# A change to a kernel

A Trainium2 kernel in raw Bass. Each change is traced through the code before it is run; then its result is given, and at the end why.

## The inputs

The reference program's inputs, by name, type and shape:

~~~text
L0_attn_hidden_states: float32 [4, 512, 512]
L0_attn_attention_mask: int32 [2, 1024]
L0_attn_ln_g: float32 [512]
L0_attn_ln_b: float32 [512]
L0_attn_Wq: float32 [512, 512]
L0_attn_bq: float32 [512]
L0_attn_Wqa: float32 [512, 512]
L0_attn_bqa: float32 [512]
L0_attn_Wk: float32 [512, 512]
L0_attn_bk: float32 [512]
L0_attn_Wka: float32 [512, 512]
L0_attn_bka: float32 [512]
L0_attn_Wv: float32 [512, 512]
L0_attn_bv: float32 [512]
L0_ffn_gate_w: int32 [2048, 512]
L0_ffn_gate_scale: float32 [2048]
L0_ffn_up_w: int32 [2048, 512]
L0_ffn_up_scale: float32 [2048]
L0_ffn_down_w: int32 [512, 2048]
L0_ffn_down_scale: float32 [512]
L1_attn_Wq: float32 [512, 2048]
L1_attn_Wk: float32 [512, 2048]
L1_attn_Wv: float32 [512, 2048]
L1_attn_Wz: float32 [512, 2048]
L1_attn_Wa: float32 [512, 16]
L1_attn_Wb: float32 [512, 16]
L1_attn_conv_q_w: float32 [2048, 4]
L1_attn_conv_k_w: float32 [2048, 4]
L1_attn_conv_v_w: float32 [2048, 4]
L1_attn_norm_w: float32 [2048]
L1_attn_Wout: float32 [2048, 512]
L1_ffn_Wg: float32 [8, 512, 512]
L1_ffn_Wu: float32 [8, 512, 512]
L1_ffn_Wd: float32 [8, 512, 512]
L1_ffn_Wr: float32 [512, 8]
L1_ffn_temperature: float32 [1]
~~~

## The kernel

This version passes the check below. Parts that the changes do not touch are left out, as marked.

~~~python
import math
from contextlib import ExitStack, contextmanager
import numpy as np
import concourse.bass as bass
from concourse import mybir
F32 = mybir.dt.float32
F32R = mybir.dt.float32r
I32 = mybir.dt.int32
ALU = mybir.AluOpType
ACT = mybir.ActivationFunctionType
AX = mybir.AxisListType
P = 128
BATCH, SEQ, HID = 4, 512, 512
TOK = BATCH * SEQ
KC = HID // P
NTT = TOK // P
TPB = SEQ // P
# ... lines 18 to 27 left out
def product(pe, out, left, right, first=True, last=True):
    n = len(left)
    for k in range(n):
# ... lines 31 to 33 left out
        done = pe.matmul(out, ll, rh, start=False, stop=last and k == n - 1)
# ... lines 35 to 44 left out
def wait_apart(eng, sem, value):
    eng.wait_ge(sem, value)
    if not isinstance(value, int):
        eng.nop(nofuse=True)
class Chain:
    def __init__(self, eng, sem, base=0, apart=False):
        self.eng, self.sem, self.n, self.base, self.apart = eng, sem, 0, base, apart
    def link(self, ins):
        ins.then_inc(self.sem, 1)
        self.n += 1
        (wait_apart if self.apart else type(self.eng).wait_ge)(self.eng, self.sem, self.base + self.n)
# ... lines 56 to 59 left out
class Norm(Part):
    def __init__(self, nc, ctx, name, mem, rows=None, banks=None, normalise=True, rms=None, store=None):
        sem = Sems(nc, name)
        self.mem, self.normalise, self.turn, self.rms, self.store = mem, normalise, banks is not None, rms, store
# ... lines 64 to 68 left out
        if rms:
# ... lines 70 to 72 left out
            self.s_root = sem("root")
            self.s_res = sem("res")
# ... lines 75 to 81 left out
        self.s_turn = sem("turn")
# ... lines 83 to 87 left out
    def load(self, sp, g):
        for t in range(TPB):
            sp.dma_start(self.res[t], self.saved[:, bass.ds((g * TPB + t) * HID, HID)]).then_inc(self.s_res, 16)
# ... lines 91 to 93 left out
    def sync(self, sp):
# ... lines 95 to 98 left out
        if self.store is not None:
# ... lines 100 to 104 left out
            sp.wait_ge(self.s_store, 16 * BATCH)
    def statistics(self, dve, g):
        if self.rms:
            wait_apart(dve, self.s_res, (g + 1) * (16 * TPB))
            for t in range(TPB):
                dve.scalar_tensor_tensor(self.row(g, t), self.row(g, t), self.ms[:, bass.ds(g * TPB + t, 1)],
                                         self.res[t], op0=ALU.mult, op1=ALU.add).then_inc(self.s_sum, 1)
# ... lines 112 to 118 left out
        dve.tensor_scalar(self.std[:, :], self.mv[:, :, 1], LN_EPS, None, ALU.add).then_inc(self.s_var, 1)
# ... lines 120 to 127 left out
    def vector(self, dve):
        dve.sem_inc(self.s_lo, TPB)
        if self.rms:
            dve.tensor_reduce(self.ms[:, :], self.ssum.rearrange("p (j h) -> p j h", h=HEADS), AX.X,
                              ALU.add).then_inc(self.s_ms, 1)
            dve.wait_ge(self.s_ms, 1)
            dve.tensor_scalar(self.ms[:, :], self.ms[:, :], 1.0 / (HEADS * HDIM), RMS_EPS,
                              ALU.mult, ALU.add).then_inc(self.s_ms, 1)
# ... lines 136 to 146 left out
        with dve.Fori(0, BATCH - 1) as g:
# ... lines 148 to 156 left out
        for t in range(TPB):
            remainder(BATCH - 1, t)
# ... lines 159 to 163 left out
    def root(self, pool, g):
        wait_apart(pool, self.s_var, g + 1)
        pool.tensor_tensor(self.rstd[:, :], self.std[:, :], self.mem["minus_half"][:, 0:TPB],
                           ALU.pow).then_inc(self.s_std, 1)
    def gpsimd(self, pool):
# ... lines 169 to 172 left out
        if self.normalise:
            with pool.Fori(0, BATCH) as g:
                self.root(pool, g)
    def scalar(self, act):
        if self.turn:
            with act.Fori(0, BATCH) as g:
# ... lines 179 to 184 left out
    def tensor(self, pe):
        if self.turn:
            with pe.Fori(0, BATCH) as g:
# ... lines 188 to 195 left out
def gated_units(nc, name, mem, w_gate, w_up, w_down, units, before, name_after, scales=None, expert_weight=None,
                store=None):
    x_tok, xT_hi, xT_lo = mem["x_tok"], mem["xT_hi"], mem["xT_lo"]
    quantised = scales is not None
    with phase(nc) as ctx:
        sem = Sems(nc, name)
        def sb(what, shape, dt=F32):
            return ctx.enter_context(nc.sbuf_tensor(f"{name}_{what}", shape, dt))
        def bank(what):
            return ctx.enter_context(nc.psum_tensor(f"{name}_{what}", [P, 512], F32))
# ... lines 206 to 220 left out
        G = [bank(f"G{r}") for r in range(2)]
        U = [bank(f"U{r}") for r in range(2)]
        D = [bank(f"D{r}") for r in range(TPB)]
# ... lines 224 to 232 left out
        s_hhi = sem("hhi")
        s_hlo = sem("hlo")
# ... lines 235 to 241 left out
        after = Norm(nc, ctx, name_after, mem, store=store)
        NB = 2
        CH = FPU * BATCH
        def rotated(eng, before, body):
            before()
            with eng.Fori(0, units // 2 - 1) as i:
                body(i, False)
            body(units // 2 - 1, True)
        def weight_split_hi(act, pair, u, p):
            for m in range(3):
                if quantised:
                    act.wait_ge(s_deq, u * 3 + (m + 1))
                elif m == 0:
                    act.wait_ge(s_raw[p], pair * 48 + 48)
                act.activation(w_hi[p][m][:, :], flat[p][m], ACT.Copy).then_inc(s_whi, 1)
        with nc.Block() as block:
            @block.sync
            def _(sp):
                if quantised:
                    for t, src in ((scale_gate, scales[0]), (scale_up, scales[1]), (scale_down, scales[2])):
                        sp.dma_start(t[:, :], src).then_inc(s_const, 16)
                def load(u, p):
                    for m, w in enumerate((w_gate, w_up, w_down)):
                        src = w[u, :, :] if isinstance(u, int) else w[bass.ds(u, 1), :, :].rearrange("a p n -> (a p) n")
                        sp.dma_start(raw[p][m][:, :], src).then_inc(s_raw[p], 16)
# ... lines 267 to 273 left out
                with sp.Fori(1, units // 2) as i:
# ... lines 275 to 279 left out
            def _(pe):
                for part in ahead:
                    part.tensor(pe)
                pe.sem_inc(s_ahead, 1)
                pe.sem_inc(s_d, 2 * TPB)
                def gate_up(u, t, p):
# ... lines 286 to 288 left out
                    for f in range(FPU):
# ... lines 290 to 292 left out
                        for m, (out, done) in enumerate(((G, s_g), (U, s_u))):
# ... lines 294 to 296 left out
                            product(pe, out[f][:, :], left, right).then_inc(done, 1)
                def down(u, t, p):
                    s = u * BATCH + t
                    pe.wait_ge(s_hlo, s * FPU + 2 + FPU)
                    for tt in range(TPB):
                        pe.wait_ge(s_acc, s * TPB + (tt + 1))
                        at = slice(tt * P, (tt + 1) * P)
                        left = [(in_hi[t % 2][:, f, at], in_lo[t % 2][:, f, at]) for f in range(FPU)]
# ... lines 305 to 307 left out
                def body(i, last):
                    steps = [(2 * i + p, t, p) for p in range(2) for t in range(BATCH)]
                    for n, step in enumerate(steps):
# ... lines 311 to 314 left out
                        down(*step)
                rotated(pe, lambda: gate_up(0, 0, 0), body)
            @block.scalar
            def _(act):
# ... lines 319 to 326 left out
                def step(u, t, p):
                    for f in range(FPU):
                        r = u * CH + (t * FPU + f)
                        act.wait_ge(s_g, r + 1)
                        wait_apart(act, s_h, r + 1)
                        if quantised:
                            sc = scale_gate[:, bass.ds(u * FPU + f, 1)]
                            act.activation(gated[f][:, :], G[f][:, :], ACT.Silu, scale=sc).then_inc(s_silu, 1)
                        else:
                            act.activation(gated[f][:, :], G[f][:, :], ACT.Silu).then_inc(s_silu, 1)
                        act.wait_ge(s_h, r + 3)
                        act.wait_ge(s_d, (u * BATCH + t) * TPB + TPB)
                        act.activation(in_hi[t % 2][:, f, :], inner[f][:, :], ACT.Copy).then_inc(s_hhi, 1)
                def body(i, last):
                    for p in range(2):
                        for t in range(BATCH):
                            step(2 * i + p, t, p)
                            if t == 1 and not (last and p):
                                act.wait_ge(s_d, (2 * i + p) * (BATCH * TPB) + 2 * TPB)
# ... lines 346 to 348 left out
            def _(pool):
                pool.sem_inc(s_hlo, 2)
# ... lines 351 to 358 left out
                def body(i, last):
                    for p in range(2):
                        for t in range(BATCH):
                            for f in range(FPU):
                                r = (2 * i + p) * CH + (t * FPU + f)
                                pool.wait_ge(s_hhi, r + 1)
                                pool.tensor_tensor(in_lo[t % 2][:, f, :], inner[f][:, :],
                                                   f32(in_hi[t % 2][:, f, :]), ALU.subtract).then_inc(s_hlo, 1)
                            if t == 1 and not (last and p):
                                weight_split_lo(2 * i + p + 1, 1 - p)
                            if last and p and t:
                                after.root(pool, t - 1)
                    if last:
                        after.root(pool, BATCH - 1)
                rotated(pool, lambda: None, body)
            @block.vector
            def _(dve):
                dve.sem_inc(s_h, NB)
                dve.sem_inc(s_acc, TPB)
                def dequantise(pair, p):
                    dve.wait_ge(s_raw[p], pair * 48 + 48)
# ... lines 380 to 382 left out
                    for f in range(FPU):
                        last = dve.scalar_tensor_tensor(flat[p][2][:, f * HID:(f + 1) * HID],
                                                        raw[p][2][:, f * HID:(f + 1) * HID], 128.0,
                                                        scale_down[:, :], op0=ALU.subtract, op1=ALU.mult)
                    last.then_inc(s_deq, 1)
                def inner_chunks(u, t, p):
                    for f in range(FPU):
# ... lines 390 to 392 left out
                        dve.wait_ge(s_hlo, r + 1)
                        if quantised:
                            ins = dve.scalar_tensor_tensor(inner[f][:, :], U[f][:, :],
                                                           scale_up[:, bass.ds(u * FPU + f, 1)], gated[f][:, :],
                                                           op0=ALU.mult, op1=ALU.mult)
                        else:
                            ins = dve.tensor_tensor(inner[f][:, :], U[f][:, :], gated[f][:, :], ALU.mult)
                        ins.then_inc(s_h, 1)
                def add(u, t, p, e):
                    for tt in range(TPB):
                        s = (u * BATCH + t) * TPB + tt
# ... lines 404 to 407 left out
                        if expert_weight is None:
                            ins = dve.tensor_tensor(row, D[tt][:, :], row, ALU.add)
                        else:
                            ins = dve.scalar_tensor_tensor(row, D[tt][:, :],
                                                           expert_weight[:, bass.ds(e + j * EXPERTS, 1)], row,
                                                           op0=ALU.mult, op1=ALU.add)
# ... lines 414 to 419 left out
                def rows_done(u, t):
                    dve.wait_ge(s_acc, (u * BATCH + t) * TPB + 2 * TPB)
                    after.rows_done(dve, t)
                def body(i, last):
                    steps = [(2 * i + p, t, p) for p in range(2) for t in range(BATCH)]
                    for n, (u, t, p) in enumerate(steps):
# ... lines 426 to 433 left out
                        add(u, t, p, i)
                    if last:
                        rows_done(u, BATCH - 1)
                rotated(dve, lambda: inner_chunks(0, 0, 0), body)
def until(eng, sem, value):
    if not isinstance(value, int) or value > 0:
        eng.wait_ge(sem, value)
def pooled_attention(nc, mem, x, w, biases):
    x_tok, ident = mem["x_tok"], mem["ident"]
    NAMES = ("q", "qa", "k", "ka", "v")
    SCALE = 1.0 / math.sqrt(HID)
    with phase(nc) as ctx:
        sem = Sems(nc, "pool")
        def sb(what, shape, dt=F32):
            return ctx.enter_context(nc.sbuf_tensor(f"pool_{what}", shape, dt))
        w_hi = {n: sb(f"w{n}_hi", [P, KC, HID], F32R) for n in NAMES}
        w_lo = {n: sb(f"w{n}_lo", [P, KC, HID], F32R) for n in NAMES}
        h_hi, h_lo = sb("h_hi", [P, KC, SEQ], F32R), sb("h_lo", [P, KC, SEQ], F32R)
        m_hi, m_lo = sb("m_hi", [P, KC, SEQ], F32R), sb("m_lo", [P, KC, SEQ], F32R)
        xn = sb("xn", [P, TPB, HID])
        hf = [sb(f"hf{j}", [P, SEQ]) for j in range(2)]
# ... lines 455 to 461 stand in the diff
        stats, mv = sb("stats", [P, TPB, 6]), sb("mv", [P, TPB, 2])
        var, rstd = sb("var", [P, TPB]), sb("rstd", [P, TPB])
        stats2, mv2 = sb("stats2", [P, TPB, 6]), sb("mv2", [P, TPB, 2])
        var2, rstd2 = sb("var2", [P, TPB]), sb("rstd2", [P, TPB])
        banks = [ctx.enter_context(nc.psum_tensor(f"pool_bank{j}", [P, SEQ], F32)) for j in range(4)]
        turned = [ctx.enter_context(nc.psum_tensor(f"pool_turned{j}", [P, TPB, P], F32)) for j in range(2)]
        back = [ctx.enter_context(nc.psum_tensor(f"pool_back{j}", [P, HID], F32)) for j in range(2)]
        G_, B_, BQ, BQA, BK, BKA, BV = (lambda k, n=n: col[:, n * KC + k:n * KC + k + 1] for n in range(7))
        staging = {"q": qf, "k": kf, "qa": mixed, "v": vf, "ka": res}
        ORDER = ("q", "k", "qa", "v", "ka")
# ... lines 472 to 478 left out
        s_ones = sem("ones")
        s_n1 = sem("n1")
        s_r1 = sem("r1")
        s_t = sem("t")
        s_hf = sem("hf")
        s_hhi, s_hlo = sem("hhi"), sem("hlo")
        s_mm = sem("mm")
# ... lines 486 to 511 stand in the diff
                view = x_tok[:, :].rearrange("p (j n) -> p j n", n=HID)
                def row(b):
                    sp.dma_start(view[:, b * TPB:(b + 1) * TPB, :],
                                 x[b, :, :].rearrange("(j p) n -> p j n", p=P)).then_inc(s_x, 16)
                    sp.wait_ge(s_x, (b + 1) * 16)
# ... lines 517 to 523 left out
                for b in range(1, BATCH):
                    row(b)
            @block.tensor
            def _(pe):
                def weights_ready(n):
                    at = ORDER.index(n)
                    pe.wait_ge(s_wlo_p if at % 2 else s_wlo_d, at // 2 + 1)
                def chunks(kind, b, rh, rl):
                    for m in range(KC):
                        at = place(kind, b, m)
                        until(pe, s_ev, at - 3)
                        product(pe, banks[m][:, :],
                                [(w_hi[kind][:, k, m * P:(m + 1) * P], w_lo[kind][:, k, m * P:(m + 1) * P])
                                 for k in range(KC)],
                                [(rh[:, k, :], rl[:, k, :]) for k in range(KC)]).then_inc(s_mm, 1)
                def turn(b):
                    pe.wait_ge(s_n1, b * N1 + N1)
                    for k in range(KC):
                        until(pe, s_hf, b * KC + (k - 1))
# ... lines 543 to 583 stand in the diff
                for n, c in ((0, 3), (1, 5)):
                    act.activation(scaled[:, n * KC:(n + 1) * KC], col[:, c * KC:(c + 1) * KC], ACT.Copy,
                                   scale=SCALE).then_inc(s_scaled, 1)
                act.wait_ge(s_scaled, 2)
                def split_hi(n):
                    act.wait_ge(s_raw[n], 16)
                    act.activation(w_hi[n][:, :, :], staging[n][:, :, :], ACT.Copy).then_inc(s_whi, 1)
                def bank(kind, b, m):
                    act.wait_ge(s_mm, place(kind, b, m) + 1)
                    return banks[m][:, :]
                def turn(b, first=False):
                    for k in range(KC):
                        act.wait_ge(s_t, b * KC + (k + 1))
                        until(act, s_hlo, b * KC + (k - 1))
                        act.activation(hf[k % 2][:, :], turned[k % 2][:, :, :].rearrange("p a b -> p (a b)"),
                                       ACT.Identity, bias=B_(k), scale=G_(k)).then_inc(s_hf, 1)
                        act.wait_ge(s_hf, b * KC + (k + 1))
# ... lines 601 to 652 stand in the diff
                def weight_lo(at):
                    n = ORDER[at]
                    pool.wait_ge(s_whi, at + 1)
                    pool.tensor_tensor(w_lo[n][:, :, :], staging[n][:, :, :], f32(w_hi[n][:, :, :]),
                                       ALU.subtract).then_inc(s_wlo_p, 1)
                def split_lo(hi_sem, lo_sem, hi, lo, src, b):
                    for m in range(KC):
                        pool.wait_ge(hi_sem, b * KC + (m + 1))
                        pool.tensor_tensor(lo[:, m, :], src(m), f32(hi[:, m, :]), ALU.subtract).then_inc(lo_sem, 1)
# ... lines 662 to 688 stand in the diff
                        x_tok[:, bass.ds(b * (TPB * HID) + t * HID, HID)]
                def weight_lo(at):
                    n = ORDER[at]
                    dve.wait_ge(s_whi, at + 1)
                    dve.tensor_tensor(w_lo[n][:, :, :], staging[n][:, :, :], f32(w_hi[n][:, :, :]),
                                      ALU.subtract).then_inc(s_wlo_d, 1)
                def first_norm(b, first=False):
                    wait_apart(dve, s_x, b * 16 + 16)
                    at = b * N1
                    for t in range(TPB):
                        dve.bn_stats(stats[:, t, :], row(b, t)).then_inc(s_n1, 1)
                    for t in range(TPB):
                        wait_apart(dve, s_n1, at + (t + 1))
                        dve.bn_aggr(mv[:, t, :], stats[:, t, :]).then_inc(s_n1, 1)
                    for t in range(TPB):
                        dve.wait_ge(s_n1, at + (TPB + t + 1))
                        dve.tensor_scalar(var[:, t:t + 1], mv[:, t, 1:2], LN_EPS, None, ALU.add).then_inc(s_n1, 1)
                    dve.wait_ge(s_r1, b + 1)
                    if not first:
                        dve.wait_ge(s_t, b * KC)
# ... lines 709 to 733 stand in the diff
                        dve.wait_ge(s_b, b * TPB + (t + 1))
                        dve.tensor_tensor(row(b, t), row(b, t), back[t % 2][:, :], ALU.add).then_inc(s_add, 1)
                        wait_apart(dve, s_add, b * TPB + (t + 3))
                        dve.bn_stats(stats2[:, t, :], row(b, t)).then_inc(s_n2, 1)
                    for t in range(TPB):
                        wait_apart(dve, s_n2, at + (t + 1))
                        dve.bn_aggr(mv2[:, t, :], stats2[:, t, :]).then_inc(s_n2, 1)
                    for t in range(TPB):
                        dve.wait_ge(s_n2, at + (TPB + t + 1))
                        dve.tensor_scalar(var2[:, t:t + 1], mv2[:, t, 1:2], LN_EPS, None, ALU.add).then_inc(s_n2, 1)
                    dve.wait_ge(s_r2, b + 1)
                    for t in range(TPB):
                        dve.tensor_scalar(row(b, t), row(b, t), mv2[:, t, 0:1], rstd2[:, t:t + 1],
                                          ALU.subtract, ALU.mult).then_inc(s_n2, 1)
                def prologue():
                    dve.memset(ones[:, :], 1.0).then_inc(s_ones, 1)
                    dve.wait_ge(s_ones, 1)
# ... lines 751 to 766 stand in the diff
        self.mem, self.w, self.n, self.n_tok = mem, w, n, n_tok
        self.by_token, self.by_feature = by_token, by_feature
        (self.w_hi, self.w_lo), (self.w_f, self.rows) = parts, plain
        self.prod, self.turned = banks
        self.s_w, self.s_hi, self.s_lo = sem("w"), sem("hi"), sem("lo")
        self.s_p = sem("p")
# ... lines 773 to 775 left out
        self.s_out = sem("out")
# ... lines 777 to 784 left out
    def sync(self, sp):
        if self.by_feature is not None:
            with sp.Fori(0, BATCH) as b:
                wait_apart(sp, self.s_r, b + 1)
                sp.dma_start(self.by_feature[:, bass.ds(b * SEQ, SEQ)], self.rows[0:self.n, :]).then_inc(self.s_out, 16)
            sp.wait_ge(self.s_out, 16 * BATCH)
    def vector(self, dve):
        n = self.n_tok
        with dve.Fori(0, BATCH) as b:
# ... lines 794 to 796 left out
        dve.wait_ge(self.s_c, BATCH)
        if self.by_feature is not None:
            dve.wait_ge(self.s_out, 16 * BATCH)
    def scalar(self, act):
        for b in range(BATCH):
            act.wait_ge(self.s_p, b + 1)
            if b:
                act.wait_ge(self.s_t, b)
                if self.by_feature is not None:
                    act.wait_ge(self.s_out, 16 * b)
            act.activation(self.rows, self.prod, ACT.Copy).then_inc(self.s_r, 1)
    def tensor(self, pe):
        xT_hi, xT_lo = self.mem["xT_hi"], self.mem["xT_lo"]
        pe.wait_ge(self.s_lo, 1)
        for b in range(BATCH):
# ... lines 812 to 823 left out
        pe.wait_ge(self.s_c, BATCH)
def lagged_attention(nc, mem, w_heads, w_out, conv, norm_w, tables, band, lag_a, lag_b, saved, before):
# ... lines 826 to 828 left out
    STEPS = HEADS * BATCH
    CONV = LAGS
    SPLIT_AT = {1: (0, 1), 2: (2, 3), 3: (4,)}
    with phase(nc) as ctx:
        sem = Sems(nc, "lag")
        def sb(what, shape, dt=F32):
            return ctx.enter_context(nc.sbuf_tensor(f"lag_{what}", shape, dt))
        def bank(what, shape=(P, SEQ)):
            return ctx.enter_context(nc.psum_tensor(f"lag_{what}", list(shape), F32))
# ... lines 838 to 860 left out
        ones = sb("ones", [P, 1])
        ssum = mem["ssum"]
        A, B = bank("A"), bank("B")
        scores = bank("scores", (P, TPB, 256))
        NORM_AT = 160
        VT, O = bank("VT"), bank("O")
        OP = [bank(f"OP{j}") for j in range(2)]
# ... lines 868 to 884 left out
        s_n2 = sem("n2")
        s_rn = sem("rn")
        s_b = sem("b")
        s_gate = sem("gate")
        s_p1 = sem("p1")
        s_p2 = sem("p2")
# ... lines 891 to 896 left out
        def slots(eng, task):
            def slot(i, c):
                steps = []
                for lag in range(4):
                    ok = not isinstance(i, int) or 0 <= 8 * i + c - lag < STEPS
                    steps.append(Step(i, c - lag) if ok else None)
                task(*steps)
            for c in range(3):
                slot(0, c)
            with eng.Fori(0, STEPS // 8 - 1) as i:
                for c in range(3, 11):
                    slot(i, c)
            for c in range(3, 11):
                slot(STEPS // 8 - 1, c)
        class Step:
            def __init__(self, i, c):
                if not isinstance(i, int):
                    self.s, self.head = i * 8 + c, i * 2 + c // BATCH
                else:
                    self.s, self.head = 8 * i + c, 2 * i + c // BATCH
                self.b, self.buf, self.wbuf = c % BATCH, c % 2, (c // BATCH) % 2
                self.known = isinstance(i, int)
            def past(self, eng, sem_, per=1, back=1):
                until(eng, sem_, (self.s - (back - 1)) * per)
            def past_apart(self, eng, sem_):
                self.past(eng, sem_)
                if not self.known:
                    eng.nop(nofuse=True)
            def now(self, eng, sem_, per=1, part=None):
                eng.wait_ge(sem_, self.s * per + (per if part is None else part))
        def next_head(st):
            return not st.known or st.head + 1 < HEADS
        def at(t, col):
            return t[:, bass.ds(col, 1)]
        with nc.Block() as block:
            @block.sync
            def _(sp):
                def load(head):
                    one = slice(head, head + 1) if isinstance(head, int) else bass.ds(head, 1)
# ... lines 936 to 941 left out
                for t, src in ((cos_sin[:, :, :].rearrange("p a n -> p (a n)"), tables), (band_t[:, :], band),
                               (conv_t[:, :], conv), (norm_t[:, :], norm_w)):
                    sp.dma_start(t, src).then_inc(s_const, 16)
# ... lines 945 to 947 left out
                def task(f, l1, l2, l3):
                    if f:
# ... lines 950 to 954 left out
                        src = lag_b[slice(row, row + 1) if isinstance(row, int) else bass.ds(row, 1),
                                    f.b * SEQ:(f.b + 1) * SEQ]
                        sp.dma_start(b_row[:, 0:SEQ], src.to_broadcast([P, SEQ])).then_inc(s_b, 16)
# ... lines 958 to 967 left out
            def _(pe):
                def projection(st, n, out, done):
                    cols = slice(st.b * SEQ, (st.b + 1) * SEQ)
                    product(pe, out[:, :],
                            [(w_hi[st.wbuf][:, n, k, :], w_lo[st.wbuf][:, n, k, :]) for k in range(KC)],
                            [(xT_hi[:, k, cols], xT_lo[:, k, cols]) for k in range(KC)]).then_inc(done, 1)
# ... lines 974 to 979 left out
                def task(f, l1, l2, l3):
# ... lines 981 to 988 left out
                    if l2:
                        l2.now(pe, s_p2)
# ... lines 991 to 1021 left out
                    if l1:
                        l1.now(pe, s_sqr, 2)
                        l1.past(pe, s_p1)
                        for n in range(2):
                            for t in range(TPB):
                                col = NORM_AT + n * TPB + t
                                pe.matmul(scores[:, 0, col:col + 1], squares[:, n, t * P:(t + 1) * P], ones[:, :],
# ... lines 1029 to 1047 left out
            def _(act):
                def split_hi(head, buf, mats):
                    act.wait_ge(s_raw, head * 32 + 32)
                    for n in mats:
                        if n < 4:
                            act.activation(w_hi[buf][:, n, :, :], raw[:, n, :, :], ACT.Copy).then_inc(s_whi, 1)
                        else:
                            act.activation(wo_hi[buf][:, :], raw_out[:, :], ACT.Copy).then_inc(s_whi, 1)
# ... lines 1056 to 1058 left out
                split_hi(0, 0, range(5))
# ... lines 1060 to 1062 left out
                def task(f, l1, l2, l3):
                    if f:
                        for n, (done, src, out) in enumerate(((s_q, A, s_sq), (s_k, B, s_sk))):
                            f.now(act, done)
                            f.past(act, s_cqk, 8, 2)
                            act.activation(act_in[n][f.buf][:, PAD:], src[:, :], ACT.Silu).then_inc(out, 1)
# ... lines 1069 to 1080 left out
                    if l1:
                        l1.now(act, s_b, 16)
                        l1.past_apart(act, s_p1)
                        for t in range(TPB):
                            tok = l1.b * TPB + t
                            last = act.activation(gate[:, t, :], b_row[:, t * P:t * P + BAND], ACT.Tanh,
                                                  scale=at(lag_a, l1.head + tok * HEADS))
# ... lines 1088 to 1125 left out
            def _(pool):
                def split_lo(head, buf, mats):
                    for n in mats:
                        pool.wait_ge(s_whi, head * 5 + (n + 1))
                        if n < 4:
                            pool.tensor_tensor(w_lo[buf][:, n, :, :], raw[:, n, :, :], f32(w_hi[buf][:, n, :, :]),
                                               ALU.subtract).then_inc(s_wlo, 1)
                        else:
                            pool.tensor_tensor(wo_lo[buf][:, :], raw_out[:, :], f32(wo_hi[buf][:, :]),
                                               ALU.subtract).then_inc(s_wlo, 1)
# ... lines 1136 to 1139 left out
                def task(f, l1, l2, l3):
                    if f:
                        f.past(pool, s_s, 1, 2)
                        for n, (c, out) in enumerate(((cq, rot_q[f.buf][:, 0:SEQ]), (ck, rot_k[f.buf][:, :]))):
                            f.now(pool, s_cqk, 8, 7 + n)
                            pool.tensor_tensor(out, c[:, :], cos_sin[:, 0, :], ALU.mult).then_inc(s_cos, 1)
# ... lines 1146 to 1148 left out
                    if l1:
# ... lines 1150 to 1153 left out
                        pool.tensor_tensor(prob[:, :, :], prob[:, :, :],
                                           band_t[:, :].unsqueeze(1).to_broadcast([P, TPB, BAND]),
                                           ALU.mult).then_inc(s_p2, 1)
# ... lines 1157 to 1163 left out
            def _(dve):
                for part in ahead:
                    part.vector(dve)
                dve.sem_inc(s_acc, 2)
# ... lines 1168 to 1173 left out
                dve.memset(ones[:, :], 1.0).then_inc(s_init, 1)
                dve.tensor_scalar(lag_a, lag_a, 0.5, None, ALU.mult).then_inc(s_init, 1)
# ... lines 1176 to 1182 left out
                def task(f, l1, l2, l3):
# ... lines 1184 to 1202 left out
                    if l2:
                        l2.now(dve, s_ot)
                        l2.now(dve, s_sz)
                        dve.scalar_tensor_tensor(y[:, :], O[:, :], at(norm_t, l2.head), y[:, :],
                                                 op0=ALU.mult, op1=ALU.mult).then_inc(s_y, 1)
                    if l3:
                        for t in range(TPB):
# ... lines 1210 to 1212 left out
                            dve.tensor_tensor(row, OP[t % 2][:, :], row, ALU.add).then_inc(s_acc, 1)
                    if f:
                        for n, (rot, sw) in enumerate(((rot_q[f.buf][:, 0:SEQ], swapped[0]),
                                                       (rot_k[f.buf][:, :], swapped[1]))):
                            f.now(dve, s_swap[n], 32)
                            dve.tensor_tensor(sw[:, :], sw[:, :], cos_sin[:, 1, :], ALU.mult).then_inc(s_rot, 1)
                        for n, (rot, sw) in enumerate(((rot_q[f.buf][:, 0:SEQ], swapped[0]),
# ... lines 1220 to 1222 left out
                            dve.tensor_tensor(rot, rot, sw[:, :], ALU.add).then_inc(s_rot, 1)
                    if l1:
                        l1.now(dve, s_s)
                        l1.past(dve, s_rn)
                        dve.tensor_scalar(norm2[:, :], scores[:, 0, NORM_AT:NORM_AT + 2 * TPB], 1e-24, None,
                                          ALU.max).then_inc(s_n2, 1)
                        l1.now(dve, s_gate)
                        l1.past(dve, s_o)
                        dve.scalar_tensor_tensor(prob[:, :, :], gate[:, :, :], 1.0, scores[:, :, 0:BAND],
                                                 op0=ALU.add, op1=ALU.mult).then_inc(s_p1, 1)
# ... lines 1233 to 1235 left out
class Route(Part):
    CENTER, LOWER, UPPER = 1.0 / math.e, 0.5 - math.log(4.0 / 3.0), 0.5
    def __init__(self, nc, ctx, logits, temperature, number):
        sem = Sems(nc, "route")
# ... lines 1240 to 1244 left out
        self.key, self.picked, self.both, self.left = (tile(n) for n in ("key", "picked", "both", "left"))
        self.best, self.total, self.none, self.some = (small(n, [P, NTT]) for n in ("best", "total", "none", "some"))
        self.num, self.temp, self.inv_t = small("num", [P, EXPERTS]), small("temp", [P, 1]), small("inv_t", [P, 1])
        self.s_in, self.s_own, self.s_t = sem("in"), sem("own"), sem("t")
# ... lines 1249 to 1251 left out
    def early(self, sp):
        sp.dma_start(self.num, self.number).then_inc(self.s_in, 16)
        sp.dma_start(self.temp, self.temperature.rearrange("(a n) -> a n", a=1).to_broadcast([P, 1])).then_inc(self.s_in, 16)
# ... lines 1255 to 1262 left out
    def vector(self, dve):
        inh, dist, zone, wz, fb, out = self.inh, self.dist, self.zone, self.wz, self.fb, self.out
        key, picked, both, left = self.key, self.picked, self.both, self.left
# ... lines 1266 to 1269 left out
        dve.reciprocal(self.inv_t, self.temp).then_inc(self.s_t, 1)
        step = Chain(dve, self.s_own).link
# ... lines 1272 to 1274 left out
        step(dve.scalar_tensor_tensor(zone, inh, UPPER, zone, op0=ALU.is_le, op1=ALU.mult))
# ... lines 1276 to 1306 left out
def program(nc, a, out):
    lag_b = nc.dram_tensor("lag_b_scratch", [2 * HEADS, TOK], F32, kind="Internal").ap()
# ... lines 1309 to 1347 left out
def kernel(**inputs):
# ... lines 1349 to 1404 left out
    result = run_bass_kernel_spmd(nc, [host], core_ids=[0])
    return result.results[0]["out"].reshape(BATCH, SEQ, HID)
~~~

## The check

Each version is built for the chip and then run in the instruction-level simulator with its race detector on. The run must end, and the outputs must be finite and agree with the reference within bounds. A version can fail by a data race, a semaphore race, a deadlock, NaN or inf, wrong values, a read of memory that it has not written, or a refusal by the build. The simulator fills memory that was never written with NaN and refuses most reads of bytes that still belong to an earlier tile. The race detector takes semaphore waits and drains, with what follows from them, as order. Queue order serves between TensorE's matmuls and transposes, except in the row-tile case below; on another engine it does not order a compute instruction's write after an earlier compute instruction's read, whatever the distance. It also counts as data races, when nothing orders them, two engines on one PSUM bank and 32-partition quadrant, reads included; two matmuls from different row tiles of one tiling mode into one bank and quadrant; and two Pool instructions in which different Q7 cores both read or both write the same 16 partitions, the cores being counted from each operand's start partition. A wait on an engine's compute instruction covers its earlier compute instructions. Most reads of SBUF or PSUM bytes last written under another tensor's name are refused, padding included.

## Change 1, to the kernel above

~~~diff
--- before.py
+++ after.py
@@ -455,7 +455,6 @@
         qf, kf, vf = sb("qf", [P, KC, SEQ]), sb("kf", [P, KC, SEQ]), sb("vf", [P, KC, SEQ])
         mixed, res = sb("mixed", [P, KC, SEQ]), sb("res", [P, KC, SEQ])
         expw = [sb(f"expw{j}", [P, SEQ]) for j in range(KC)]
-        cum = sb("cum", [P, SEQ])
         ones = sb("ones", [P, 1])
         col = sb("col", [P, 7 * KC])
         scaled = sb("scaled", [P, 2 * KC])
@@ -486,26 +485,34 @@
         s_ev = sem("ev")
         s_qhi, s_qlo = sem("qhi"), sem("qlo")
         s_mhi, s_mlo = sem("mhi"), sem("mlo")
-        s_p1 = sem("p1")
-        s_p2 = sem("p2")
+        s_step = {k: sem(f"step_{k}") for k in ("qa", "ka")}
+        s_gain = {k: sem(f"gain_{k}") for k in ("qa", "ka")}
+        s_out = {k: sem(f"out_{k}") for k in ("qa", "ka")}
         s_b = sem("b")
         s_add = sem("add")
         s_n2 = sem("n2")
         s_r2 = sem("r2")
         N1 = 4 * TPB
         N2 = 4 * TPB
-        ROW = 6 * KC
+        ROW = 4 * KC
         FRONT, SLOT = 3 * KC, 5 * KC
         def place(kind, b, m):
-            if kind in ("v", "ka"):
-                return FRONT + b * SLOT + ("v", "ka").index(kind) * KC + m
-            n = ("q", "k", "qa").index(kind) * KC + m
-            return n if isinstance(b, int) and b == 0 else FRONT + (b - 1) * SLOT + 2 * KC + n
+            if isinstance(b, int) and b == 0 and kind in ("q", "k", "qa"):
+                return ("q", "k", "qa").index(kind) * KC + m
+            if isinstance(b, int) and b == BATCH - 1 and kind == "ka":
+                return FRONT + b * SLOT + KC + m
+            own = b if kind in ("v", "ka") else b - 1
+            return FRONT + own * SLOT + ("v", "q", "ka", "k", "qa").index(kind) * KC + m
+        def step(b, m, n):
+            return b * ROW + (m // 2 * 8 + n * 2 + m % 2)
         def in_slots(eng, prologue, slot):
             prologue()
-            with eng.Fori(0, BATCH - 1) as i:
+            slot(0, 1)
+            with eng.Fori(1, BATCH - 1) as i:
                 slot(i, i + 1)
             slot(BATCH - 1, None)
+        def later(b):
+            return not isinstance(b, int) or b > 0
         with nc.Block() as block:
             @block.sync
             def _(sp):
@@ -543,41 +550,44 @@
                         for t in range(TPB):
                             last = pe.transpose(turned[k % 2][:, t, :], xn[:, t, k * P:(k + 1) * P], ident[:, :])
                         last.then_inc(s_t, 1)
-                def queries_and_keys(b, first=False):
-                    if first:
-                        weights_ready("q")
+                def queries(b):
                     pe.wait_ge(s_hlo, b * KC + KC)
                     chunks("q", b, h_hi, h_lo)
-                    if first:
-                        weights_ready("k")
-                    chunks("k", b, h_hi, h_lo)
                 def query_weights(b):
                     pe.wait_ge(s_qlo, b * KC + KC)
                     chunks("qa", b, m_hi, m_lo)
                 def prologue():
                     turn(0)
-                    queries_and_keys(0, True)
+                    weights_ready("q")
+                    queries(0)
+                    weights_ready("k")
+                    chunks("k", 0, h_hi, h_lo)
                     weights_ready("qa")
                     query_weights(0)
                     weights_ready("v")
                     weights_ready("ka")
-                def slot(b, nxt):
-                    chunks("v", b, h_hi, h_lo)
-                    pe.wait_ge(s_mlo, b * KC + KC)
-                    chunks("ka", b, m_hi, m_lo)
-                    if nxt is not None:
-                        turn(nxt)
-                        queries_and_keys(nxt)
-                    pe.wait_ge(s_p2, b * ROW + (ROW + 1))
+                def turn_back(b):
+                    pe.wait_ge(s_out["ka"], b * KC + KC)
                     for t in range(TPB):
                         pe.wait_ge(s_add, b * TPB + (t + 1))
                         for m in range(KC):
                             last = pe.transpose(back[t % 2][:, m * P:(m + 1) * P], res[:, m, t * P:(t + 1) * P],
                                                 ident[:, :])
                         last.then_inc(s_b, 1)
+                def slot(b, nxt):
+                    chunks("v", b, h_hi, h_lo)
+                    if later(b):
+                        turn_back(b - 1)
                     if nxt is not None:
+                        turn(nxt)
+                        queries(nxt)
+                    pe.wait_ge(s_mlo, b * KC + KC)
+                    chunks("ka", b, m_hi, m_lo)
+                    if nxt is not None:
+                        chunks("k", nxt, h_hi, h_lo)
                         query_weights(nxt)
                 in_slots(pe, prologue, slot)
+                turn_back(BATCH - 1)
             @block.scalar
             def _(act):
                 act.wait_ge(s_col, 16)
@@ -601,52 +611,59 @@
                         if not first:
                             act.wait_ge(s_mm, place("v", b - 1, KC - 1) + 1)
                         act.activation(h_hi[:, k, :], hf[k % 2][:, :], ACT.Copy).then_inc(s_hhi, 1)
-                def queries_and_keys(b, first=False):
+                def queries(b):
                     for m in range(KC):
                         src = bank("q", b, m)
-                        if not first:
-                            act.wait_ge(s_p1, b * ROW)
+                        until(act, s_gain["qa"], b * KC)
                         act.activation(qf[:, m, :], src, ACT.Identity, bias=BQ(m)).then_inc(s_ev, 1)
+                def split_queries(b):
+                    for m in range(KC):
                         act.wait_ge(s_ev, place("q", b, m) + 1)
-                        if not first:
+                        if later(b):
                             act.wait_ge(s_mm, place("ka", b - 1, KC - 1) + 1)
                         act.activation(m_hi[:, m, :], qf[:, m, :], ACT.Copy).then_inc(s_qhi, 1)
-                    if first:
-                        split_hi("qa")
-                        split_hi("v")
+                def keys(b):
                     for m in range(KC):
-                        act.activation(kf[:, m, :], bank("k", b, m), ACT.Identity, bias=BK(m)).then_inc(s_ev, 1)
-                def exponentials(kind, b, column, free_sem, free_value):
+                        src = bank("k", b, m)
+                        until(act, s_out["qa"], b * KC)
+                        act.activation(kf[:, m, :], src, ACT.Identity, bias=BK(m)).then_inc(s_ev, 1)
+                def exponentials(kind, b, column, other, rows_of_other):
                     for m in range(KC):
                         src = bank(kind, b, m)
-                        if free_sem is not None:
-                            act.wait_ge(free_sem, free_value)
+                        if later(rows_of_other):
+                            act.wait_ge(s_out[other], (rows_of_other - 1) * KC + (m + 1))
                         act.activation(expw[m][:, :], src, ACT.Exp, bias=scaled[:, column + m:column + m + 1],
                                        scale=SCALE).then_inc(s_ev, 1)
                 def split_mixed(b):
                     for m in range(KC):
-                        act.wait_ge(s_p1, b * ROW + (m + 1) * 6)
+                        act.wait_ge(s_out["qa"], b * KC + (m + 1))
                         act.wait_ge(s_mm, place("qa", b, KC - 1) + 1)
                         act.activation(m_hi[:, m, :], mixed[:, m, :], ACT.Copy).then_inc(s_mhi, 1)
                 def prologue():
                     split_hi("q")
                     split_hi("k")
                     turn(0, True)
-                    queries_and_keys(0, True)
-                    exponentials("qa", 0, 0, None, 0)
+                    queries(0)
+                    split_queries(0)
+                    split_hi("qa")
+                    keys(0)
+                    split_hi("v")
+                    exponentials("qa", 0, 0, "ka", 0)
                     split_hi("ka")
-                    split_mixed(0)
                 def slot(b, nxt):
                     for m in range(KC):
                         src = bank("v", b, m)
-                        act.wait_ge(s_p2, b * ROW + 1)
+                        until(act, s_out["ka"], b * KC)
                         act.activation(vf[:, m, :], src, ACT.Identity, bias=BV(m)).then_inc(s_ev, 1)
-                    exponentials("ka", b, KC, s_p1, b * ROW + ROW)
                     if nxt is not None:
                         turn(nxt)
-                        queries_and_keys(nxt)
-                        exponentials("qa", nxt, 0, s_p2, b * ROW + (ROW + 1))
-                        split_mixed(nxt)
+                        queries(nxt)
+                    split_mixed(b)
+                    exponentials("ka", b, KC, "qa", b + 1)
+                    if nxt is not None:
+                        split_queries(nxt)
+                        keys(nxt)
+                        exponentials("qa", nxt, 0, "ka", nxt)
                 in_slots(act, prologue, slot)
             @block.gpsimd
             def _(pool):
@@ -662,27 +679,46 @@
                 def root(b, steps, n, src, out, done):
                     pool.wait_ge(steps, b * n + 3 * TPB)
                     pool.tensor_tensor(out[:, :], src[:, :], mem["minus_half"][:, 0:TPB], ALU.pow).then_inc(done, 1)
-                def front_lo(b):
+                def split_h(b):
                     split_lo(s_hhi, s_hlo, h_hi, h_lo, lambda m: hf[m % 2][:, :], b)
-                    split_lo(s_qhi, s_qlo, m_hi, m_lo, lambda m: qf[:, m, :], b)
+                def gain(kind, b, pair, by):
+                    for m in (2 * pair, 2 * pair + 1):
+                        pool.wait_ge(s_step[kind], step(b, m, 0) + 1)
+                        pool.tensor_tensor(expw[m][:, :], expw[m][:, :], by[:, m, :],
+                                           ALU.mult).then_inc(s_gain[kind], 1)
+                def result(kind, b, pair, by, out):
+                    for m in (2 * pair, 2 * pair + 1):
+                        pool.wait_ge(s_step[kind], step(b, m, 3) + 1)
+                        pool.tensor_tensor(out[:, m, :], expw[m][:, :], by[:, m, :], ALU.mult).then_inc(s_out[kind], 1)
                 def prologue():
                     root(0, s_n1, N1, var, rstd, s_r1)
-                    split_lo(s_hhi, s_hlo, h_hi, h_lo, lambda m: hf[m % 2][:, :], 0)
+                    split_h(0)
                     weight_lo(1)
                     split_lo(s_qhi, s_qlo, m_hi, m_lo, lambda m: qf[:, m, :], 0)
                     weight_lo(3)
-                    split_lo(s_mhi, s_mlo, m_hi, m_lo, lambda m: mixed[:, m, :], 0)
                 def slot(b, nxt):
                     if nxt is not None:
                         root(nxt, s_n1, N1, var, rstd, s_r1)
-                        front_lo(nxt)
-                    root(b, s_n2, N2, var2, rstd2, s_r2)
+                    gain("qa", b, 0, qf)
                     if nxt is not None:
-                        split_lo(s_mhi, s_mlo, m_hi, m_lo, lambda m: mixed[:, m, :], nxt)
+                        split_h(nxt)
+                    result("qa", b, 0, kf, mixed)
+                    gain("qa", b, 1, qf)
+                    result("qa", b, 1, kf, mixed)
+                    split_lo(s_mhi, s_mlo, m_hi, m_lo, lambda m: mixed[:, m, :], b)
+                    if later(b):
+                        root(b - 1, s_n2, N2, var2, rstd2, s_r2)
+                    gain("ka", b, 0, mixed)
+                    if nxt is not None:
+                        split_lo(s_qhi, s_qlo, m_hi, m_lo, lambda m: qf[:, m, :], nxt)
+                    until(pool, s_b, b * TPB)
+                    result("ka", b, 0, vf, res)
+                    gain("ka", b, 1, mixed)
+                    result("ka", b, 1, vf, res)
                 in_slots(pool, prologue, slot)
+                root(BATCH - 1, s_n2, N2, var2, rstd2, s_r2)
             @block.vector
             def _(dve):
-                dve.sem_inc(s_p2, 1)
                 dve.sem_inc(s_add, 2)
                 def row(b, t):
                     return x_tok[:, (b * TPB + t) * HID:(b * TPB + t + 1) * HID] if isinstance(b, int) else \
@@ -709,25 +745,26 @@
                     for t in range(TPB):
                         dve.tensor_scalar(xn[:, t, :], row(b, t), mv[:, t, 0:1], rstd[:, t:t + 1],
                                           ALU.subtract, ALU.mult).then_inc(s_n1, 1)
-                def pooling(kind, b, m, sem_, at, gain, by, out):
-                    chain = Chain(dve, sem_, at)
-                    dve.wait_ge(s_ev, place(kind, b, m) + 1)
-                    e = expw[m]
-                    chain.link(dve.tensor_tensor_scan(cum[:, :], ones[:, :].to_broadcast([P, SEQ]), e[:, :], 0.0, ALU.mult, ALU.add))
-                    chain.link(dve.reciprocal(cum[:, :], cum[:, :]))
-                    chain.link(dve.tensor_tensor(e[:, :], e[:, :], cum[:, :], ALU.mult))
-                    chain.link(dve.tensor_tensor(e[:, :], e[:, :], gain, ALU.mult))
-                    chain.link(dve.tensor_tensor_scan(cum[:, :], ones[:, :].to_broadcast([P, SEQ]), e[:, :], 0.0, ALU.mult, ALU.add))
-                    chain.link(dve.tensor_tensor(out, cum[:, :], by, ALU.mult))
-                def first_pooling(b, first=False):
-                    if not first:
-                        dve.wait_ge(s_mlo, b * KC)
-                    for m in range(KC):
-                        pooling("qa", b, m, s_p1, b * ROW + 6 * m, qf[:, m, :], kf[:, m, :], mixed[:, m, :])
-                def second_pooling(b):
-                    dve.wait_ge(s_add, b * TPB + 2)
-                    for m in range(KC):
-                        pooling("ka", b, m, s_p2, b * ROW + (6 * m + 1), mixed[:, m, :], vf[:, m, :], res[:, m, :])
+                def pooling(kind, b, out):
+                    every = ones[:, :].to_broadcast([P, SEQ])
+                    done = s_step[kind]
+                    def own(m, n):
+                        dve.wait_ge(done, step(b, m, n) + 1)
+                    for pair in range(KC // 2):
+                        both = [(m, expw[m][:, :], out[:, m, :]) for m in (2 * pair, 2 * pair + 1)]
+                        for m, e, c in both:
+                            dve.wait_ge(s_ev, place(kind, b, m) + 1)
+                            dve.tensor_tensor_scan(c, every, e, 0.0, ALU.mult, ALU.add).then_inc(done, 1)
+                        for m, e, c in both:
+                            own(m, 0)
+                            dve.reciprocal(c, c).then_inc(done, 1)
+                        for m, e, c in both:
+                            own(m, 1)
+                            dve.wait_ge(s_gain[kind], b * KC + (m + 1))
+                            dve.tensor_tensor(c, e, c, ALU.mult).then_inc(done, 1)
+                        for m, e, c in both:
+                            own(m, 2)
+                            dve.tensor_tensor_scan(e, every, c, 0.0, ALU.mult, ALU.add).then_inc(done, 1)
                 def second_norm(b):
                     at = b * N2
                     for t in range(TPB):
@@ -751,16 +788,17 @@
                     weight_lo(0)
                     first_norm(0, True)
                     weight_lo(2)
-                    first_pooling(0, True)
-                    weight_lo(4)
                 def slot(b, nxt):
                     if nxt is not None:
                         first_norm(nxt)
-                    second_pooling(b)
-                    second_norm(b)
-                    if nxt is not None:
-                        first_pooling(nxt)
+                    pooling("qa", b, mixed)
+                    if later(b):
+                        second_norm(b - 1)
+                    else:
+                        weight_lo(4)
+                    pooling("ka", b, res)
                 in_slots(dve, prologue, slot)
+                second_norm(BATCH - 1)
 class Projection(Part):
     def __init__(self, nc, ctx, name, mem, w, n, by_token, n_tok, parts, plain, banks, by_feature=None):
         sem = Sems(nc, name)
~~~

### Trace

1. Inventory, in diff order.
 - The `cum` tile (2 KiB per partition) goes.
 - `s_p1`, `s_p2` become `s_step`, `s_gain`, `s_out` for "qa" and "ka". `ROW` is 16. `place` is renumbered, `step` and `later` are added, and slot 0 is peeled from the loop.
 - TensorE: `turn_back(b - 1)` moves after `v`; the slot order is v, q, ka, k, qa. A last `turn_back(3)` follows.
 - ScalarE: queries, split_queries, keys, `exponentials` and `split_mixed` are reordered with new waits.
 - Pool: `gain` and `result` take the multiplies, with `split_h(nxt)` between them.
 - VectorE: `pooling` works in pairs and uses `out` as scratch. `weight_lo(4)` moves from the prologue into slot 0, and `second_norm` lags by one row.

2. Numbering of `place`. `FRONT` = 12, `SLOT` = 20. q0 = 0..3, k0 = 4..7, qa0 = 8..11, v0 = 12..15, q1 = 16..19, ka0 = 20..23, k1 = 24..27, qa1 = 28..31, v1 = 32..35. In the middle, v2 = 52..55 and q3 = 56..59. At the end v3 = 72..75, and the int case for ka3 gives 12 + 60 + 4 = 76..79. TensorE issues exactly this order, and ScalarE increments `s_ev` in it: q0, k0, qa0, v0, q1, ka0, k1, qa1. `until(pe, s_ev, at - 3)` therefore frees each bank correctly.

3. Numbering of `step`. VectorE increments in the order n = 0 (m even, m odd), n = 1, and so on per pair. For m = 3, n = 2: 8 + 4 + 1 = 13, so the wait is for 14, and that is the fourteenth increment. `ROW` = 16 matches KC * 4. The counts agree.

4. Does Pool's `gain` overwrite `expw[m]` while the first scan reads it? It waits for `step(b, m, 0) + 1`, the end of that scan. VectorE's product waits for `s_gain`, the second scan waits for n = 2, and `result` waits for n = 3. The scratch in `out[:, m, :]` is last read by the second scan, which `result` has waited for. Ordered.

5. Is `mixed` overwritten by VectorE's first scan of row b + 1 while old readers run? The scan waits for `s_ev` of qa(b + 1, m). ScalarE's exponential waited for `s_out["ka"]` at b*4 + m + 1, which follows `gain("ka")` of that pair and the m_lo split in Pool's stream; `split_mixed` precedes it on ScalarE. Ordered. `res` in row b is written only after `second_norm(b - 1)` has waited for all of its `s_b`.

6. Staging reuse. `mixed` holds raw "qa" and `res` raw "ka". The scan into `mixed` in row 0 follows `s_ev` 9, hence qa0, hence `weights_ready("qa")`, hence `weight_lo(2)`. The scan into `res` follows `s_ev` 21, hence ka0, hence `weights_ready("ka")`. No overwrite arises.

7. `first_norm(1)` now comes straight after `weight_lo(2)` on VectorE. Can its `bn_aggr` into `mv` race with row 0's reads of `mv`? `weight_lo(2)` waits for `s_whi` 3, from `split_hi("qa")`, which is issued after `queries(0)` waited for `s_mm`. TensorE issued q0 after `turn(0)` waited for `s_n1` 16. The chain covers row 0's reads. Closed.

8. Startup progress, prologue. VectorE: `weight_lo(0)`, `first_norm(0)`, `weight_lo(2)`, giving `s_wlo_d` = 2. ScalarE: splits q, k, turn 0, q0, m_hi, split qa, k0, split v, exp qa0, split ka, giving `s_whi` = 5. Pool: root, h_lo, `weight_lo(1)`, q_lo, `weight_lo(3)`, giving `s_wlo_p` = 2. TensorE: turn 0, q0, k0, qa0, then `weights_ready("v")`, which passes at `s_wlo_p` 2.

9. TensorE's next instruction is `weights_ready("ka")`. `ORDER.index("ka")` = 4, even, so it waits for `s_wlo_d` >= 4 // 2 + 1 = 3. The value is 2. The third increment is `weight_lo(4)`, now in the `else:` of VectorE's `slot(0, 1)`, after `pooling("qa", b, mixed)`. Can VectorE get there while TensorE is held?

10. VectorE slot 0: `first_norm(1)` needs `s_r1` 2, which Pool's `root(1)` provides, and `s_t` 4, already reached by turn 0. Then `pooling("qa", 0, mixed)`. Pair 0 scans at `s_ev` 9 and 10, takes reciprocals, and waits for `s_gain["qa"]` 1 and 2, which Pool's `gain("qa", 0, 0, qf)` gives. Pair 0 completes. Pair 1 scans, takes reciprocals, then for m = 2 executes `dve.wait_ge(s_gain[kind], b * KC + (m + 1))`, value 3.

11. `s_gain["qa"]` 3 comes from `gain("qa", b, 1, qf)`. Pool's slot order is root(1), gain pair 0, `split_h(nxt)`, result pair 0, gain pair 1. With nxt = 1, `split_h(1)` first executes `pool.wait_ge(hi_sem, b * KC + (m + 1))`, `s_hhi` >= 5. After row 0, `s_hhi` is 4. What raises it?

12. Only ScalarE's `turn(1)`. In its slot 0 that follows the loop over v: `bank("v", 0, 0)` waits for `s_mm` >= 13. `s_mm` stands at 12 after qa0. The thirteenth increment is TensorE's `chunks("v", 0, ...)`, the first line of slot 0, issued after the prologue's `weights_ready("ka")`. `turn(1)` also needs `s_t` 5 from a transpose later still in TensorE's stream.

13. The circle: TensorE waits for `s_wlo_d` 3 (VectorE `weight_lo(4)`); VectorE, ahead of it, waits for `s_gain["qa"]` 3; Pool, ahead of that gain, waits for `s_hhi` 5; ScalarE, ahead of `turn(1)`, waits for `s_mm` 13; TensorE, ahead of v0, is the first waiter. Is there another source? `s_wlo_d` is raised only in VectorE's `weight_lo`, and the priming add in `pooled_attention` touches only `s_add`. Before the change `weight_lo(4)` stood in the prologue after a pooling that ran on VectorE alone, so no Pool wait lay before it.

14. Remaining places. The peeled slot has int b = 0, and `later(0)` is False, so the `else` branch is indeed taken once. The final row's calls are consistent. Operands: Pool's new products read and write SBUF tiles only (`expw`, `qf`, `kf`, `mixed`, `vf`, `res`), so the bar on PSUM in the Trainium skill's GPSIMD reference does not touch them. SBUF shrinks by 2 KiB.

15. Weighing. No race was found on the way into slot 0, and operand forms and space raise nothing. The circle of step 13 depends on no timing: every schedule reaches it in the first slot, with all four engines held. The forecast is a deadlock.

Verdict before the run: it deadlocks (chance of passing: 3 in 100).

### Result

The version deadlocked.

~~~text
DeadlockException: Deadlock detected!
simulate(): machine quiescent with 22 timeline(s) still parked — deadlock:
  core 0 I-1151: parked on SemWait { wait: SyncWait { sync_type: semaphore, id: 119, ant_name: Some("pool_mm"), wait_mode: sem_ge_imm, wait_value: Some(13), wait_reg: None }, receive_overhead_ns: 8 }
  core 0 I-1508: parked on SemWait { wait: SyncWait { sync_type: semaphore, id: 117, ant_name: Some("pool_hhi"), wait_mode: sem_ge_imm, wait_value: Some(5), wait_reg: None }, receive_overhead_ns: 35 }
[cut]
~~~

## Trying a fix

Step 13 found it: I-1151 awaits `pool_mm` 13, I-1508 `pool_hhi` 5; the other parked lines are cut. `split_h(nxt)` ahead of pair 1's `gain` also closes a slot 1 circle through `turn_back(0)`, `s_add` 3. Moving the gain forward cures both; moving `weights_ready("ka")` cures one.

~~~diff
--- before.py
+++ after.py
@@ -701,8 +701,8 @@
                         root(nxt, s_n1, N1, var, rstd, s_r1)
                     gain("qa", b, 0, qf)
+                    gain("qa", b, 1, qf)
                     if nxt is not None:
                         split_h(nxt)
                     result("qa", b, 0, kf, mixed)
-                    gain("qa", b, 1, qf)
                     result("qa", b, 1, kf, mixed)
                     split_lo(s_mhi, s_mlo, m_hi, m_lo, lambda m: mixed[:, m, :], b)
~~~

Both "qa" gains now need only VectorE's scans, so its pooling finishes and reaches `weight_lo(4)` in slot 0 and `second_norm(b - 1)` later, which release TensorE before Pool needs `s_hhi`. The counts and each tile's waits stay as they were, and no space is added. The second circle should be gone too. What remains is a race that the early deadlock hid, or one behind left-out lines; neither shows in the printed chains. Chance of passing: 85 in 100.

The patched version passed the check.

The pass confirms that one Pool move opens both circles. One phrase above is too strong: Pool may already stand at its `s_hhi` wait when VectorE releases TensorE. What counts is that nothing VectorE needs for that release stands behind the wait. It bears out the simulated order only, since the patched version was not run on a chip. The patch cures the fault and gives up the start of `split_h(nxt)` before pair 1's first scans. By the code, untested, moving `weights_ready("ka")` to just before ka0 and `turn_back(b - 1)` behind `queries(nxt)` would serve instead.

## Why change 1 failed

The deciding rule comes from the code: each stream stops at its first unmet wait, so no increment may stand behind a wait that depends on it. Before the change, the pooling ahead of `weight_lo(4)` ran on VectorE alone, and TensorE issued `turn(nxt)` ahead of the transposes that wait for `s_add`. A chip would hang too: the Trainium skill's page on debugging hangs names unsatisfiable semaphore waits as a cause.

The trace in hindsight. One clause is false: step 13 says that no Pool wait lay before `weight_lo(4)` in the earlier kernel, but `first_norm(0, True)` waited there for `s_r1` 1, which Pool's `root(0, ...)` raises. What the earlier pooling lacked was a wait that depends on `split_h(1)`, so the forecast is untouched. Steps 9 to 13 decided it, and their counts hold when recounted.

Step 14 was brief and did not run slot 1, so the second circle went unseen: `s_add` stands at its priming of 2 when `turn_back(0)` asks for 3 at t = 2. No run reached it. The patched version does not have it, because both "qa" gains now precede `split_h(nxt)` and VectorE reaches `second_norm(0)`. The failing run confirms the startup circle. The closed race questions of steps 4 to 7 are supported by the simulator pass of the patched version.

To carry over. When work is moved between engines, or a step that another engine waits for, one-time like `weight_lo(4)` or repeated like `second_norm`, slides behind other work, follow each engine's first unmet wait through the prologue and the first two slots, and check that no increment stands behind a wait that depends on it.
